# A change to a kernel

A Trainium2 kernel in raw Bass for eight cores. Each change is traced through the code before it is run; then its result is given, and at the end why.

## The inputs

From the reference program:

~~~python
kernel_name = 'mk_recurrent_d1_jaxref_2048_3717c6'
~~~

The reference program's inputs, by name, type and shape, before any split over the cores:

~~~text
L0_attn_x: float32 [4, 4096, 2048]
L0_attn_nu_log: float32 [256]
L0_attn_theta_log: float32 [256]
L0_attn_B_re: float32 [256, 2048]
L0_attn_B_im: float32 [256, 2048]
L0_attn_C_re: float32 [2048, 256]
L0_attn_C_im: float32 [2048, 256]
L0_attn_D: float32 [2048]
L0_ffn_w_router: float32 [2048]
L0_ffn_b_router: float32 []
L0_ffn_norm1_w: float32 [2048]
L0_ffn_wv: float32 [2048, 2048]
L0_ffn_bv: float32 [2048]
L0_ffn_wo: float32 [2048, 2048]
L0_ffn_norm2_w: float32 [2048]
L0_ffn_w_gate: float32 [2048, 5632]
L0_ffn_w_up: float32 [2048, 5632]
L0_ffn_w_down: float32 [5632, 2048]
~~~

## The kernel

This version passes the check below. Parts that the changes do not touch are left out, as marked.

~~~python
import numpy as np
import contextlib
import concourse.bass as bass
import concourse.mybir as mybir
from concourse.bass_utils import run_bass_kernel_spmd
F32 = mybir.dt.float32
BF16 = mybir.dt.bfloat16
U8 = mybir.dt.uint8
AL = mybir.AluOpType
AF = mybir.ActivationFunctionType
D = 2048
NK = 16
T = 2048
TS = 1024
NSUB = 2
FFC = 44
NG = 2
NR = 5
NWT = 32 + 2 * FFC + 3 * NK
L = 512
NCH = T // L
INV_D = float(np.float32(1.0 / D))
TWOPI = float(np.float32(2 * np.pi))
PI = float(np.pi)
C_NU, C_TH, C_MAG, C_COS, C_SIN = 0, 2, 4, 6, 8
C_S1, C_S2 = 10, 12
C_SW = 14
C_GR, C_GIM = 16, 18
C_BS = 20
C_T1, C_GAM = 24, 26
C_WR, C_WI = 28, 30
STARTS = [3, 6, 9, 12, 14, 16, 19, 21]
def stream_tile(w):
    if w < 64:
        return w % 32
    return 32 + (w - 64) % (NWT - 32)
def w_p3(s, e):
    return 32 * s + e
def w_p4(s, d):
    return 32 * s + NK + d
def w_p5(s, j):
    return 64 + (NWT - 32) * s + 2 * j
def w_p6(s, d):
    return 64 + (NWT - 32) * s + 2 * FFC + 3 * d
def unit_bank(u):
    return u % 4 if u < 32 else (u - 32) % 6
def gu_pair(s, n):
    return n % 3 if s == 0 else (n + 2) % 4
def dn_bank(d):
    return 4 if d % 2 == 0 else 0
def xh_no(s, d):
    if s == 0:
        return d if d < 8 else None
    return None if 4 <= d < 10 else 8 + d if d < 4 else 2 + d
def hsq_no(s, d):
    return 32 + NK * s + d
R_START = 24
def u_units(c):
    return 3 * c if c < NCH else 3 * NCH + 2 * (c - NCH)
def build_nc():
    nc = bass.Bass("TRN2", target_bir_lowering=False)
    xT = nc.dram_tensor("xT", [D, T], F32, kind="ExternalInput")
    xNB = nc.dram_tensor("xNB", [D, T], F32, kind="ExternalInput")
    wst = nc.dram_tensor("wst", [NWT, 128, 2048], F32, kind="ExternalInput")
    Bcat = nc.dram_tensor("Bcat", [128, NK * 512], F32, kind="ExternalInput")
    vparams = nc.dram_tensor("vparams", [128, 64], F32, kind="ExternalInput")
    router_w = nc.dram_tensor("router_w", [128, 16], F32, kind="ExternalInput")
    lru_in = nc.dram_tensor("lru_in", [128, 4], F32, kind="ExternalInput")
    brouter = nc.dram_tensor("brouter", [128, 1], F32, kind="ExternalInput")
    cmask = nc.dram_tensor("cmask", [128, 1], F32, kind="ExternalInput")
    out_d = nc.dram_tensor("out", [D, T], F32, kind="ExternalOutput")
    hsp = nc.dram_tensor("hspill", [D, T], F32)
    rowsp = nc.dram_tensor("rowspill", [2 * NSUB, TS], F32)
    m_bc = nc.alloc_sbuf_tensor("m_bc", [128, T], F32)
    r_bc = nc.alloc_sbuf_tensor("r_bc", [128, T], F32)
    rr1_bc = nc.alloc_sbuf_tensor("rr1_bc", [128, T], F32)
    mask_bc = nc.alloc_sbuf_tensor("mask_bc", [128, T], U8)
    Hbf = nc.alloc_sbuf_tensor("Hbf", [128, 4 * T], BF16)
    vp = nc.alloc_sbuf_tensor("vp", [128, 64], F32)
    small = nc.alloc_sbuf_tensor("small", [128, 32], F32)
    ones_f = nc.alloc_sbuf_tensor("ones_f", [128, 128], F32)
    ones_bf = nc.alloc_sbuf_tensor("ones_bf", [128, 128], BF16)
    negones_bf = nc.alloc_sbuf_tensor("negones_bf", [128, 1], BF16)
    cmask_sb = nc.alloc_sbuf_tensor("cmask_sb", [128, 1], F32)
    br_sb = nc.alloc_sbuf_tensor("br_sb", [128, 1], F32)
    sw_sb = nc.alloc_sbuf_tensor("sw_sb", [128, 16], F32)
    tm = nc.alloc_sbuf_tensor("tm", [128, 80], F32)
    sw_t = nc.alloc_sbuf_tensor("sw_t", [128, 16], F32)
    arena = nc.alloc_sbuf_tensor("arena", [128, 164 * 256], F32)
    arena_bf = arena.ap().bitcast(BF16)
    def arF(off_kb, cols):
        return arena[:, off_kb * 256:off_kb * 256 + cols]
    def arB(off_kb, cols):
        return arena_bf[:, off_kb * 512:off_kb * 512 + cols]
    ps = [nc.alloc_psum_tensor("ps%d" % i, [128, 512], F32) for i in range(8)]
    x0 = [arF(4 * k, TS) for k in range(NK)]
    v_pl = [Hbf[:, e * TS:(e + 1) * TS] if e < 8 else arB(2 * e, TS) for e in range(NK)]
    h2_pl = [arB(32 + 2 * k, TS) for k in range(NK)]
    h1_pl = [arB(64 + 2 * k, TS) for k in range(NK)]
    ff_pl = [arB(2 * j if j < 16 else 96 + 2 * (j - 16) if j < 28 else 64 + 2 * (j - 28), TS)
             for j in range(FFC)]
    xl = [arF(o, TS) for o in (96, 100, 0, 4, 8, 12)]
    hr0 = [arF(104, TS), arF(108, TS)]
    accS = arF(104, TS)
    rowQ = arF(112, TS)
# ... lines 106 to 108 left out
    t5 = [arF(140, 512), arF(142, 512)]
# ... lines 110 to 126 left out
    es = contextlib.ExitStack()
    def sem(name):
        return es.enter_context(nc.semaphore(name))
    small_in = sem("small_in")
    x0_in = [sem("x0_in%d" % i) for i in range(NK)]
    xl_in = [sem("xl_in%d" % i) for i in range(6)]
    rt_in = [sem("rt_in0"), sem("rt_in1")]
    xh_in = [sem("xh_in%d" % i) for i in range(4)]
# ... lines 135 to 140 left out
    tm_in = sem("tm_in")
    row_out = sem("row_out")
    bc_in = sem("bc_in")
# ... lines 144 to 150 left out
    acc_rdy = sem("acc_rdy")
    st_acc = sem("st_acc")
    sm_mm = sem("sm_mm")
    m_rdy = sem("m_rdy")
    row_cp = sem("row_cp")
    tm_var = sem("tm_var")
    tm_root = sem("tm_root")
    w_sum = sem("w_sum")
    s2_mm = sem("s2_mm")
    rt_acc = sem("rt_acc")
    r_mm = sem("r_mm")
    mask_rdy = sem("mask_rdy")
    xl_sub = sem("xl_sub")
    h1_rdy = sem("h1_rdy")
    p_mm = sem("p_mm")
    p_ev = sem("p_ev")
    v_rdy = sem("v_rdy")
    hsq_rdy = sem("hsq_rdy")
    hsq_mm = sem("hsq_mm")
# ... lines 170 to 191 left out
    def smc(c, w=1):
        return small[:, c:c + w]
    def o_tile(s, d):
        if xh_no(s, d) is None:
            return x0[d] if s == 0 else xl[(2 * NK + d - 4) % 6]
        return xh[xh_no(s, d) % 4]
    def spill_sem(s, d):
        if xh_no(s, d) is None:
            return (spilled_x0, 128) if s == 0 else (spilled_xl[d - 4], 16)
        return spilled[xh_no(s, d) % 4], 16 * (xh_no(s, d) // 4 + 1)
    def tensor(E):
        def weights(w):
            E.wait_ge(w_in[w % NR], 16 * (w // NR + 1))
            return ring[w % NR]
        def square_sum(n, bank, first, last):
            E.wait_ge(hsq_rdy, n + 1)
            for q in range(2):
                mm = E.matmul(ps[bank + q][:, :], ones_bf[:, :], hsq[n % 2][:, q * 512:(q + 1) * 512],
                              start=first, stop=last)
            mm.then_inc(hsq_mm, 1)
        def x_sum(s):
            E.wait_ge(acc_rdy, s + 1)
            for q in range(2):
                E.matmul(ps[6 + q][:, :], ones_f[:, :], accS[:, q * 512:(q + 1) * 512],
                         start=True, stop=True).then_inc(sm_mm, 1)
        def u_pair(c, pr):
            buf = xc[xc_buf[c]]
            E.wait_ge(u_ev, u_units(c) + (1 if c < NCH else 0) + pr)
            for i in range(2):
                for k in range(NK):
                    if i == 0 and k % 4 == 0:
                        E.wait_ge(xc_in[xc_buf[c]][k // 4], 16 * xc_use[c])
                    p = k * 512 + (pr + 2 * i) * 128
                    mm = E.matmul(ps[6 + i][:, :], bcat[:, p:p + 128], buf[:, k * L:(k + 1) * L],
                                  start=k == 0, stop=k == NK - 1)
            mm.then_inc(u_mm, 1)
# ... lines 228 to 240 left out
        def b_sums():
            E.wait_ge(b_in, 16)
            for pl in range(4):
                for k in range(NK):
                    p = k * 512 + pl * 128
                    mm = E.matmul(ps[6][:, pl:pl + 1], bcat[:, p:p + 128], negones_bf[:, :],
                                  start=k == 0, stop=k == NK - 1)
            mm.then_inc(bs_mm, 1)
        E.wait_ge(ones_set, 1)
        for k in range(NK):
            square_sum(k, 4, k == 0, k == NK - 1)
        x_sum(0)
        for s in range(NSUB):
            for e in range(NK):
                wt = weights(w_p3(s, e))
                for q in range(2):
                    u = 64 * s + 2 * e + q
                    if u >= 4:
                        E.wait_ge(p_ev, u - 3 if s == 0 else u - 5)
                    for k in range(NK):
                        if e == 0 and q == 0:
                            E.wait_ge(h1_rdy, NK * s + k + 1)
                        mm = E.matmul(ps[unit_bank(u)][:, :], wt[:, k * 128:(k + 1) * 128],
                                      h1_pl[k][:, q * 512:(q + 1) * 512], start=k == 0, stop=k == NK - 1)
                    mm.then_inc(p_mm, 1)
                if s == 0 and e >= 1:
                    if e == 1:
                        E.wait_ge(row_cp, 1)
                    square_sum(NK + e - 1, 4, e == 1, False)
                if s == 1 and e < 2:
                    square_sum(hsq_no(0, NK - 2 + e), 6, False, e == 1)
            for d in range(NK):
                wt = weights(w_p4(s, d))
                for q in range(2):
                    u = 64 * s + 32 + 2 * d + q
                    if s == 0 and d == 0:
                        E.wait_ge(p_ev, u - 3)
                    elif s == 0 and d == 2:
                        E.wait_ge(row_cp, 2)
                    else:
                        E.wait_ge(p_ev, u - 5)
                    for e in range(NK):
                        if d == 0:
                            E.wait_ge(v_rdy, 32 * s + 2 * e + q + 1)
                        mm = E.matmul(ps[unit_bank(u)][:, :], wt[:, e * 128:(e + 1) * 128],
                                      v_pl[e][:, q * 512:(q + 1) * 512], start=e == 0, stop=e == NK - 1)
                    mm.then_inc(p_mm, 1)
                if s == 0 and d == 0:
                    square_sum(2 * NK - 1, 4, False, True)
                    x_sum(1)
                if d >= 2:
                    if d == 2 and s == 0:
                        E.wait_ge(m_rdy, 2)
                    elif d == 2:
                        E.wait_ge(rms_dve, 1)
# ... lines 296 to 379 left out
    def vector(E):
        def decay_part(step):
            E.wait_ge(act_set, [1, 2, 4, 5][step])
            if step == 0:
                E.tensor_single_scalar(smc(C_S2, 2), smc(C_S2, 2), 0.0, AL.max)
                E.drain()
                E.tensor_tensor(smc(C_MAG, 2), smc(C_S2, 2), smc(C_S1, 2), AL.add).then_inc(dve_set, 1)
            elif step == 1:
                E.tensor_tensor(smc(C_GAM, 2), smc(C_MAG, 2), smc(C_MAG, 2), AL.mult)
                E.drain()
                E.tensor_scalar(smc(C_GAM, 2), smc(C_GAM, 2), -1.0, 1.0, AL.mult, AL.add)
                E.drain()
                E.tensor_single_scalar(smc(C_GAM, 2), smc(C_GAM, 2), 0.0, AL.max).then_inc(dve_set, 1)
            elif step == 2:
                for i in range(8):
                    E.tensor_single_scalar(smc(C_S2, 2), smc(C_S1, 2), PI, AL.is_gt)
                    E.drain()
                    E.scalar_tensor_tensor(smc(C_S1, 2), smc(C_S2, 2), -TWOPI, smc(C_S1, 2), AL.mult, AL.add)
                    E.drain()
                E.sem_inc(dve_set, 1)
            else:
                E.tensor_tensor(smc(C_COS, 2), smc(C_S2, 2), smc(C_S2, 2), AL.mult)
                E.drain()
                E.tensor_scalar(smc(C_COS, 2), smc(C_COS, 2), -2.0, 1.0, AL.mult, AL.add)
                E.drain()
        def mean_of(s):
            for q in range(2):
                cc = s * TS + q * 512
                E.wait_ge(sm_mm, 2 * s + q + 1)
                mm = E.tensor_single_scalar(m_bc[:, cc:cc + 512], ps[6 + q][:, :], INV_D, AL.mult)
            mm.then_inc(m_rdy, 1)
            E.drain()
        M, Q = tm[:, 0:8], tm[:, 8:16]
        var, t0, rv = tm[:, 24:32], tm[:, 32:40], tm[:, 48:56]
        rc, rc2 = tm[:, 56:64], tm[:, 64:72]
        def token_var(s):
            E.wait_ge(tm_in, 32 * (s + 1))
            E.tensor_tensor(t0, M, M, AL.mult)
            E.drain()
            E.scalar_tensor_tensor(var, Q, INV_D, t0, AL.mult, AL.subtract)
            E.drain()
            E.tensor_single_scalar(t0, var, 1e-5, AL.add)
            E.drain()
            E.reciprocal(rc, t0)
            E.drain()
            E.tensor_tensor(rv, var, rc, AL.mult)
            E.drain()
            E.tensor_single_scalar(rv, rv, 1e-6, AL.add)
            E.drain()
            E.reciprocal(t0, rv)
            E.drain()
            E.tensor_tensor(rc2, t0, rc, AL.mult).then_inc(tm_var, 1)
        def router_acc(t):
            k, acc = t % NK, xh[2 + t // NK]
            E.wait_ge(rt_in[t % 2], 16 * (t // 2 + 1))
            if k == 0:
                E.tensor_single_scalar(acc, xh[t % 2], sw_sb[:, 0:1], AL.mult).then_inc(rt_acc, 1)
            else:
                E.scalar_tensor_tensor(acc, xh[t % 2], sw_sb[:, k:k + 1], acc, AL.mult, AL.add).then_inc(rt_acc, 1)
            E.drain()
        def router_mask(s):
# ... lines 441 to 449 left out
            for q in range(2):
                cs = slice(s * TS + q * 512, s * TS + (q + 1) * 512)
                mm = E.tensor_single_scalar(mask_bc[:, cs], pT[q], br_sb[:, 0:1], AL.is_lt)
            mm.then_inc(mask_rdy, 1)
        def h1_sub(s, k):
            if s == 0:
                E.tensor_tensor(x0[k], x0[k], m_bc[:, 0:TS], AL.subtract).then_inc(xl_sub, 1)
            else:
                n = NK + k
                E.wait_ge(xl_in[n % 6], 16 * (n // 6 + 1))
                E.tensor_tensor(xl[n % 6], xl[n % 6], m_bc[:, TS:2 * TS], AL.subtract).then_inc(xl_sub, 1)
        def rms_of(s):
            E.wait_ge(hsq_mm, hsq_no(s, NK))
            for q in range(2):
                E.tensor_scalar(rms2[s][:, q * 512:(q + 1) * 512], ps[6 + q][:, :], INV_D, 1e-6, AL.mult, AL.add)
            E.drain()
            E.reciprocal(rms2[s][:, 0:512], rms2[s][:, 0:512])
            E.reciprocal(rms2[s][:, 512:1024], rms2[s][:, 512:1024])
            E.drain().then_inc(rms_dve, 1)
        def h2_scale(s, i):
            if s == 1:
                E.wait_ge(hr_in[2], 16 * (i + 1))
                E.tensor_tensor(hr1, hr1, rms2[1], AL.mult).then_inc(h2_tt, 1)
                return
            buf = hr0[i % 2]
            src = x0[NK - 1 - i] if i < 8 else buf
            if i >= 8:
                E.wait_ge(hr_in[i % 2], 16 * ((i - 8) // 2 + 1))
            elif i >= 2:
                E.wait_ge(h2_rdy, i - 1)
            E.tensor_tensor(buf, src, rms2[0], AL.mult).then_inc(h2_tt, 1)
# ... lines 481 to 514 left out
        def chunk_turn():
            a, b, c, d = tab[:, re_end], tab[:, im_end], tab[:, re_one], tab[:, im_one]
            E.tensor_tensor(smc(C_WR, 2), a, c, AL.mult)
            E.tensor_tensor(smc(C_S1, 2), b, d, AL.mult)
            E.tensor_tensor(smc(C_WI, 2), a, d, AL.mult)
            E.tensor_tensor(smc(C_S2, 2), b, c, AL.mult)
            E.drain()
            E.tensor_tensor(smc(C_WR, 2), smc(C_WR, 2), smc(C_S1, 2), AL.subtract)
            E.tensor_tensor(smc(C_WI, 2), smc(C_WI, 2), smc(C_S2, 2), AL.add)
            E.drain()
            E.tensor_single_scalar(smc(C_WI, 2), smc(C_WI, 2), -1.0, AL.mult)
            E.drain()
        def nb_var_of(c):
            E.wait_ge(u_mm, u_units(c) + 1)
            E.tensor_single_scalar(nbm, ps[6][:, :], INV_D, AL.mult)
            E.drain()
            E.tensor_tensor(pT[0], nbm, nbm, AL.mult)
            E.drain()
            E.scalar_tensor_tensor(nbr, ps[7][:, :], INV_D, pT[0], AL.mult, AL.subtract).then_inc(u_ev, 1)
            E.drain()
            E.tensor_single_scalar(nbr, nbr, 1e-5, AL.add)
            E.drain()
            E.reciprocal(nbr, nbr)
            E.drain().then_inc(nb_var, 1)
# ... lines 539 to 551 left out
        def turn(g):
            ur, ui, cr, ci = upl[2 * g], upl[2 * g + 1], cpl[2 * g], cpl[2 * g + 1]
            E.tensor_tensor(pT[0], ur, Rre[g], AL.mult)
            E.tensor_tensor(cr, ui, Rim[g], AL.mult)
            E.tensor_tensor(pT[1], ur, Rim[g], AL.mult)
            E.tensor_tensor(ci, ui, Rre[g], AL.mult)
            E.drain()
            E.tensor_tensor(cr, pT[0], cr, AL.subtract)
            E.tensor_tensor(ci, pT[1], ci, AL.add)
            E.drain()
# ... lines 562 to 595 left out
        E.memset(ones_bf[:, :], 1.0)
        E.memset(negones_bf[:, :], -1.0)
        E.drain().then_inc(ones_set, 1)
        for k in range(NK):
            E.wait_ge(x0_in[k], 16)
            if k == 0:
                continue
            E.tensor_tensor(accS, x0[0] if k == 1 else accS, x0[k], AL.add)
            E.drain()
            if k % 2 == 1 and k < 9:
                decay_part(k // 2)
        E.sem_inc(acc_rdy, 1)
        mean_of(0)
        for k in range(NK):
            h1_sub(0, k)
            if k == 8:
                token_var(0)
        E.wait_ge(bc_in, 32)
        for s in range(NSUB):
            c0 = s * TS
            for e in range(NK):
                if s == 1 and e == 0:
                    E.wait_ge(bc_in, 64)
                for q in range(2):
                    n = 32 * s + 2 * e + q
                    u = 64 * s + 2 * e + q
                    cc = c0 + q * 512
                    E.wait_ge(p_mm, u + 1)
                    if n >= 2:
                        E.wait_ge(v_rdy, n - 1)
                    E.tensor_tensor(t5[q], ps[unit_bank(u)][:, :], rr1_bc[:, cc:cc + 512],
                                    AL.mult).then_inc(p_ev, 1)
                if s == 0:
                    E.wait_ge(xl_in[e % 6], 16 * (e // 6 + 1))
                    if e == 0:
                        E.tensor_copy(accS, xl[0]).then_inc(st_acc, 1)
                    else:
                        E.tensor_tensor(accS, accS, xl[e % 6], AL.add).then_inc(st_acc, 1)
                    E.drain()
                if s == 1 and e == 2:
                    rms_of(0)
                    E.wait_ge(rms_rdy, 1)
# ... lines 638 to 644 left out
            for d in range(NK):
                u = 64 * s + 32 + 2 * d
                if s == 0 and d == 1:
                    mean_of(1)
                xt = o_tile(s, d)
                n = xh_no(s, d)
                if s == 1 or n is not None:
                    if n is None:
                        m = 2 * NK + d - 4
                        E.wait_ge(xl_in[m % 6], 16 * (m // 6 + 1))
                    else:
                        E.wait_ge(xh_in[n % 4], 16 * (n // 4 + 1))
                    E.tensor_tensor(xt, xt, m_bc[:, c0:c0 + TS], AL.subtract)
                    E.drain()
                E.tensor_tensor(xt, xt, r_bc[:, c0:c0 + TS], AL.mult)
                E.drain()
                for q in range(2):
                    E.wait_ge(p_mm, u + q + 1)
                    E.tensor_tensor(xt[:, q * 512:(q + 1) * 512], xt[:, q * 512:(q + 1) * 512],
                                    ps[unit_bank(u + q)][:, :], AL.add).then_inc(p_ev, 1)
                if s == 0 and d >= 1:
                    h1_sub(1, d - 1)
                    if d == NK - 1:
                        h1_sub(1, d)
                    if d == 6:
                        token_var(1)
                if s == 1 and d < 4:
                    h2_scale(0, 12 + d)
                if s == 1 and d == 4:
# ... lines 674 to 759 left out
    def scalar(E):
        def decay_part(step):
            if step == 0:
                E.activation(smc(C_S1, 2), smc(C_NU, 2), AF.Abs)
                E.drain()
                E.activation(smc(C_S1, 2), smc(C_S1, 2), AF.Exp, bias=0.0, scale=-1.0)
                E.drain()
                E.activation(smc(C_S1, 2), smc(C_S1, 2), AF.Ln, bias=1.0, scale=1.0)
                E.copy(smc(C_S2, 2), smc(C_NU, 2))
                E.drain().then_inc(act_set, 1)
            elif step == 1:
                E.wait_ge(dve_set, 1)
                E.activation(smc(C_MAG, 2), smc(C_MAG, 2), AF.Exp, bias=0.0, scale=1.0)
                E.drain()
                E.activation(smc(C_MAG, 2), smc(C_MAG, 2), AF.Exp, bias=0.0, scale=-1.0).then_inc(act_set, 1)
                E.activation(smc(C_TH, 2), smc(C_TH, 2), AF.Exp, bias=0.0, scale=1.0)
                E.drain()
            elif step == 2:
                E.wait_ge(dve_set, 2)
                E.activation(smc(C_GAM, 2), smc(C_GAM, 2), AF.Sqrt, bias=0.0, scale=1.0).then_inc(act_set, 1)
                E.copy(smc(C_S1, 2), smc(C_TH, 2)).then_inc(act_set, 1)
            else:
                E.wait_ge(dve_set, 3)
                E.activation(smc(C_SIN, 2), smc(C_S1, 2), AF.Sin, bias=0.0, scale=1.0)
                E.activation(smc(C_S2, 2), smc(C_S1, 2), AF.Sin, bias=0.0, scale=0.5)
                E.drain().then_inc(act_set, 1)
        def square(n, src):
            if n >= 2:
                E.wait_ge(hsq_mm, n - 1)
            E.activation(hsq[n % 2], src, AF.Square, bias=0.0, scale=1.0).then_inc(hsq_rdy, 1)
        def rows_out(row, bank):
            E.copy(row[0:1, 0:512], ps[bank][0:1, :])
            E.copy(row[0:1, 512:1024], ps[bank + 1][0:1, :]).then_inc(row_cp, 1)
        def token_root(s):
            E.wait_ge(tm_var, s + 1)
            E.activation(tm[:, 56:72], tm[:, 56:72], AF.Sqrt, bias=0.0, scale=1.0).then_inc(tm_root, 1)
        def h1_scale(s, k):
            E.wait_ge(xl_sub, NK * s + k + 1)
            if s == 1:
                E.wait_ge(p_mm, 32)
            E.activation(h1_pl[k], x0[k] if s == 0 else xl[(NK + k) % 6], AF.Identity, bias=0.0,
                         scale=vp[:, 16 + k:16 + k + 1]).then_inc(h1_rdy, 1)
        def hr_load(s, i):
            if s == 0:
                k = NK - 1 - i
                E.wait_ge(*spill_sem(0, k))
                E.wait_ge(h2_rdy, i - 1)
                E.dma_start(out=hr0[i % 2], in_=hsp[k * 128:(k + 1) * 128, 0:TS]).then_inc(hr_in[i % 2], 16)
            else:
                E.wait_ge(*spill_sem(1, i))
                E.wait_ge(h2_rdy, NK + i)
                E.dma_start(out=hr1, in_=hsp[i * 128:(i + 1) * 128, TS:2 * TS]).then_inc(hr_in[2], 16)
        def h2_cast(s, i):
            n = NK * s + i
            k = NK - 1 - i if s == 0 else i
            if s == 0 and i == 0:
                E.wait_ge(spilled_x0, 128)
            E.wait_ge(h2_tt, n + 1)
            E.activation(h2_pl[k], hr0[i % 2] if s == 0 else hr1, AF.Identity, bias=0.0,
                         scale=vp[:, 32 + k:32 + k + 1]).then_inc(h2_rdy, 1)
        def nb_square(c, k):
            n = NK * c + k
            buf = xc[xc_buf[c]]
            if k % 4 == 0:
                E.wait_ge(xc_in[xc_buf[c]][k // 4], 16 * xc_use[c])
            if k >= 8:
                E.wait_ge(nsq_mm, (NK - 1) * c + k - 7)
            elif c >= 1:
                E.wait_ge(u_mm, u_units(c - 1) + 1)
            E.activation(sqr[k % 8], buf[:, k * L:(k + 1) * L], AF.Square, bias=0.0, scale=1.0).then_inc(nsq_rdy, 1)
        E.wait_ge(small_in, 80)
        for k in range(NK):
            if k % 2 == 0 and k < 8:
                decay_part(k // 2)
            E.wait_ge(x0_in[k], 16)
            square(k, x0[k])
        E.wait_ge(hsq_mm, NK)
        rows_out(rowQ, 4)
        for k in range(NK):
            h1_scale(0, k)
            if k == 10:
                token_root(0)
        for s in range(NSUB):
            for e in range(NK):
                for q in range(2):
                    u = 64 * s + 2 * e + q
                    E.wait_ge(p_ev, u + 1)
                    E.activation(v_pl[e][:, q * 512:(q + 1) * 512], t5[q], AF.Identity,
                                 bias=vp[:, 48 + e:48 + e + 1], scale=1.0).then_inc(v_rdy, 1)
                if s == 0:
                    E.wait_ge(xl_in[e % 6], 16 * (e // 6 + 1))
                    square(NK + e, xl[e % 6])
                if s == 1 and e == 2:
                    E.wait_ge(rms_dve, 1)
                    E.activation(rms2[0], rms2[0], AF.Sqrt, bias=0.0, scale=1.0).then_inc(rms_rdy, 1)
# ... lines 855 to 858 left out
            for d in range(NK):
# ... lines 860 to 864 left out
                if s == 0 and d >= 1:
                    h1_scale(1, d - 1)
                    if d == NK - 1:
                        h1_scale(1, d)
                    if d == 7:
                        token_root(1)
                if s == 1 and d < 4:
                    h2_cast(0, 12 + d)
                    if d < 2:
# ... lines 874 to 910 left out
    def sync(E):
        def rows_of(t, k, s):
            return t[k * 128:(k + 1) * 128, s * TS:(s + 1) * TS]
        def xl_load(n):
            if n >= NK + 6:
                E.wait_ge(h1_rdy, n - 5)
            elif n >= 6:
                E.wait_ge(st_acc, n - 5)
                E.wait_ge(hsq_rdy, NK + n - 5)
            elif n >= 2:
                E.wait_ge(h1_rdy, NK)
            E.dma_start(out=xl[n % 6], in_=rows_of(xT, n % NK if n < 2 * NK else n - 2 * NK + 4, 1)
                        ).then_inc(xl_in[n % 6], 16)
        def xh_load(s, d):
            n = xh_no(s, d)
            if n >= 4:
                prev = [(t, k) for t in range(2) for k in range(NK) if xh_no(t, k) == n - 4][0]
                E.wait_ge(spilled[n % 4], 16 * (n // 4))
                E.wait_ge(hsq_rdy, hsq_no(*prev) + 1)
            E.dma_start(out=xh[n % 4], in_=rows_of(xT, d, s)).then_inc(xh_in[n % 4], 16)
        def to_tokens(s):
            E.wait_ge(m_rdy, s + 1)
            E.wait_ge(row_cp, s + 1)
            E.dma_start(out=tm[:, 0:8], in_=m_bc[0:1, s * TS:(s + 1) * TS]).then_inc(tm_in, 16)
            E.dma_start(out=tm[:, 8:16], in_=rowQ[0:1, :]).then_inc(tm_in, 16)
        def to_rows(s):
            E.wait_ge(tm_root, s + 1)
            for i in range(2):
                E.dma_start(out=rowsp[2 * s + i].rearrange("(p j) -> p j", j=8),
                            in_=tm[:, 56 + 8 * i:64 + 8 * i]).then_inc(row_out, 16)
            E.wait_ge(row_out, 32 * (s + 1))
            cs = slice(s * TS, (s + 1) * TS)
            E.dma_start(out=rr1_bc[:, cs], in_=rowsp[2 * s + 1:2 * s + 2, :].broadcast_to([128, TS])
                        ).then_inc(bc_in, 16)
            E.dma_start(out=r_bc[:, cs], in_=rowsp[2 * s:2 * s + 1, :].broadcast_to([128, TS])
                        ).then_inc(bc_in, 16)
        E.dma_start(out=vp[:, :], in_=vparams.ap()).then_inc(small_in, 16)
        E.dma_start(out=small[:, 0:4], in_=lru_in.ap()).then_inc(small_in, 16)
        E.dma_start(out=sw_sb[:, :], in_=router_w.ap()).then_inc(small_in, 16)
        E.dma_start(out=br_sb[:, :], in_=brouter.ap()).then_inc(small_in, 16)
        E.dma_start(out=cmask_sb[:, :], in_=cmask.ap()).then_inc(small_in, 16)
        for k in range(NK):
            E.dma_start(out=x0[k], in_=rows_of(xT, k, 0)).then_inc(x0_in[k], 16)
        for n in range(2):
            xl_load(n)
        for d in range(3):
            xh_load(0, d)
        to_tokens(0)
        to_rows(0)
        for n in range(2, NK + 6):
            xl_load(n)
        for s in range(NSUB):
            for d in range(NK):
# ... lines 964 to 971 left out
                if s == 1 or d < 8:
                    E.wait_ge(p_ev, 64 * s + 32 + 2 * d + 2)
                    E.dma_start(out=rows_of(hsp, d, s), in_=o_tile(s, d)).then_inc(spill_sem(s, d)[0], 16)
                if s == 0 and d == 4:
                    to_tokens(1)
                if s == 0 and d == 9:
                    to_rows(1)
                if s == 0 and 1 <= d < NK - 5:
                    xl_load(NK + d + 5)
            if s == 0:
# ... lines 982 to 986 left out
        def x6_load(s, d):
            if NK * s + d >= 2:
                E.wait_ge(ep_done, 2 * (NK * s + d - 2) + 2)
            E.dma_start(out=xh[d % 2], in_=rows_of(xT, d, s)).then_inc(x6_in[d % 2], 16)
        def h6_load(s, d):
            n = NK * s + d
            if n >= 2:
                E.wait_ge(stored[d % 2], 16 * (n // 2))
            E.dma_start(out=xh[2 + d % 2], in_=rows_of(hsp, d, s)).then_inc(h6_in[d % 2], 16)
# ... lines 996 to 1017 left out
    def gpsimd(E):
        def b_load():
            E.wait_ge(p_mm, 96)
            E.dma_start(out=bcat, in_=Bcat.ap()).then_inc(b_in, 16)
        def chunk_load(c):
# ... lines 1023 to 1038 left out
            for i in range(4):
                E.dma_start(out=buf[:, 4 * i:4 * i + 4, :],
                            in_=src[:, 4 * i:4 * i + 4, cc:cc + L]).then_inc(xc_in[xc_buf[c]][i], 16)
        for w in range(64 + 2 * (NWT - 32)):
            if w >= NR:
                used = w - NR
                i = (used - 64) % (NWT - 32)
                s = (used - 64) // (NWT - 32)
# ... lines 1047 to 1071 left out
_CACHE = {}
# ... lines 1073 to 1096 left out
    def col16(v):
        return np.ascontiguousarray(np.asarray(v, f32).reshape(NK, 128).T)
    vparams = np.zeros((128, 64), f32)
# ... lines 1100 to 1117 left out
        m.update(xT=xs, xNB=xnb, cmask=cm)
        in_maps.append(m)
    return in_maps
def kernel(**inputs):
    in_maps = _pack_inputs(inputs)
    if "nc" not in _CACHE:
        _CACHE["nc"] = build_nc()
    nc = _CACHE["nc"]
    res = run_bass_kernel_spmd(nc, in_maps, core_ids=list(range(8)))
    out = np.empty((4, 4096, D), np.float32)
    for c in range(8):
        b, half = c // 2, c % 2
        out[b, half * T:(half + 1) * T, :] = res.results[c]["out"].T
    return out
~~~

## The check

Each version is built for the chip and then run in the instruction-level simulator with its race detector on. The run must end, and the outputs must be finite and agree with the reference within bounds. A version can fail by a data race, a semaphore race, a deadlock, NaN or inf, wrong values, a read of memory that it has not written, or a refusal by the build. The simulator fills memory that was never written with NaN and refuses most reads of bytes that still belong to an earlier tile.

## Change 1, to the kernel above

~~~diff
--- before.py
+++ after.py
@@ -43,7 +43,21 @@
 def w_p6(s, d):
     return 64 + (NWT - 32) * s + 2 * FFC + 3 * d
 def unit_bank(u):
-    return u % 4 if u < 32 else (u - 32) % 6
+    if u < 7:
+        return [0, 1, 2, 3, 6, 4, 5][u]
+    return [0, 1, 2, 3, 6][(u - 7) % 5] if u < 32 else (u - 32) % 6
+def unit_ahead(u):
+    return max(w for w in range(u) if unit_bank(w) == unit_bank(u))
+DVE_CAST = [2, 5, 8, 11, 14]
+NCA = NK - len(DVE_CAST)
+def act_casts(k):
+    return k + 1 - dve_casts(k)
+def dve_casts(k):
+    return len([t for t in DVE_CAST if t <= k])
+def st_tiles(e):
+    if e < 3:
+        return []
+    return [e - 3] if e < 13 else [2 * e - 16, 2 * e - 15]
 def gu_pair(s, n):
     return n % 3 if s == 0 else (n + 2) % 4
 def dn_bank(d):
@@ -70,7 +84,7 @@
     cmask = nc.dram_tensor("cmask", [128, 1], F32, kind="ExternalInput")
     out_d = nc.dram_tensor("out", [D, T], F32, kind="ExternalOutput")
     hsp = nc.dram_tensor("hspill", [D, T], F32)
-    rowsp = nc.dram_tensor("rowspill", [2 * NSUB, TS], F32)
+    rowsp = nc.dram_tensor("rowspill", [2, TS], F32)
     m_bc = nc.alloc_sbuf_tensor("m_bc", [128, T], F32)
     r_bc = nc.alloc_sbuf_tensor("r_bc", [128, T], F32)
     rr1_bc = nc.alloc_sbuf_tensor("rr1_bc", [128, T], F32)
@@ -86,6 +100,8 @@
     sw_sb = nc.alloc_sbuf_tensor("sw_sb", [128, 16], F32)
     tm = nc.alloc_sbuf_tensor("tm", [128, 80], F32)
     sw_t = nc.alloc_sbuf_tensor("sw_t", [128, 16], F32)
+    w1n = tm.ap().bitcast(BF16)[:, 112:112 + 2 * NK]
+    cpair, negc = tm[:, 24:26], tm[:, 0:NK]
     arena = nc.alloc_sbuf_tensor("arena", [128, 164 * 256], F32)
     arena_bf = arena.ap().bitcast(BF16)
     def arF(off_kb, cols):
@@ -127,6 +143,7 @@
     es = contextlib.ExitStack()
     def sem(name):
         return es.enter_context(nc.semaphore(name))
+    vp_in = sem("vp_in")
     small_in = sem("small_in")
     x0_in = [sem("x0_in%d" % i) for i in range(NK)]
     xl_in = [sem("xl_in%d" % i) for i in range(6)]
@@ -155,6 +172,14 @@
     row_cp = sem("row_cp")
     tm_var = sem("tm_var")
     tm_root = sem("tm_root")
+    w1_set = sem("w1_set")
+    c_mm = sem("c_mm")
+    c_rd = sem("c_rd")
+    var_rdy = sem("var_rdy")
+    rr_dve = sem("rr_dve")
+    rr_rdy = sem("rr_rdy")
+    r_dve = sem("r_dve")
+    r_rdy = sem("r_rdy")
     w_sum = sem("w_sum")
     s2_mm = sem("s2_mm")
     rt_acc = sem("rt_acc")
@@ -162,6 +187,7 @@
     mask_rdy = sem("mask_rdy")
     xl_sub = sem("xl_sub")
     h1_rdy = sem("h1_rdy")
+    h1_dve = sem("h1_dve")
     p_mm = sem("p_mm")
     p_ev = sem("p_ev")
     v_rdy = sem("v_rdy")
@@ -246,39 +272,64 @@
                     mm = E.matmul(ps[6][:, pl:pl + 1], bcat[:, p:p + 128], negones_bf[:, :],
                                   start=k == 0, stop=k == NK - 1)
             mm.then_inc(bs_mm, 1)
+        def c_sum(e, wt):
+            for k in range(NK):
+                mm = E.matmul(ps[7][:, 2 * e:2 * e + 2], wt[:, k * 128:(k + 1) * 128], w1n[:, 2 * k:2 * k + 2],
+                              start=k == 0, stop=k == NK - 1)
+            mm.then_inc(c_mm, 1)
         E.wait_ge(ones_set, 1)
+        E.wait_ge(w1_set, 1)
+        first = [weights(w_p3(0, e)) for e in range(2)]
+        for e in range(2):
+            c_sum(e, first[e])
         for k in range(NK):
+            if k in DVE_CAST:
+                E.wait_ge(h1_dve, dve_casts(k))
+            else:
+                E.wait_ge(h1_rdy, act_casts(k))
+            for u in range(4):
+                mm = E.matmul(ps[unit_bank(u)][:, :], first[u // 2][:, k * 128:(k + 1) * 128],
+                              h1_pl[k][:, u % 2 * 512:(u % 2 + 1) * 512], start=k == 0, stop=k == NK - 1)
+                if k == NK - 1:
+                    mm.then_inc(p_mm, 1)
             square_sum(k, 4, k == 0, k == NK - 1)
+        E.wait_ge(c_rd, 2)
         x_sum(0)
         for s in range(NSUB):
-            for e in range(NK):
+            for e in range(2 if s == 0 else 0, NK):
                 wt = weights(w_p3(s, e))
+                if s == 0:
+                    if e == 2:
+                        E.wait_ge(m_rdy, 1)
+                    E.wait_ge(c_rd, e)
+                    c_sum(e, wt)
                 for q in range(2):
                     u = 64 * s + 2 * e + q
-                    if u >= 4:
-                        E.wait_ge(p_ev, u - 3 if s == 0 else u - 5)
+                    if u in (5, 6):
+                        E.wait_ge(var_rdy, u - 4)
+                    elif u >= 7:
+                        E.wait_ge(p_ev, unit_ahead(u) + 1)
                     for k in range(NK):
-                        if e == 0 and q == 0:
-                            E.wait_ge(h1_rdy, NK * s + k + 1)
+                        if s == 1 and e == 0 and q == 0:
+                            E.wait_ge(h1_rdy, NCA + k + 1)
                         mm = E.matmul(ps[unit_bank(u)][:, :], wt[:, k * 128:(k + 1) * 128],
                                       h1_pl[k][:, q * 512:(q + 1) * 512], start=k == 0, stop=k == NK - 1)
                     mm.then_inc(p_mm, 1)
-                if s == 0 and e >= 1:
-                    if e == 1:
-                        E.wait_ge(row_cp, 1)
-                    square_sum(NK + e - 1, 4, e == 1, False)
+                if s == 0 and e >= 4:
+                    for t in st_tiles(e - 1):
+                        if t == 0:
+                            E.wait_ge(p_ev, 7)
+                        square_sum(NK + t, 4, t == 0, False)
                 if s == 1 and e < 2:
                     square_sum(hsq_no(0, NK - 2 + e), 6, False, e == 1)
             for d in range(NK):
                 wt = weights(w_p4(s, d))
                 for q in range(2):
                     u = 64 * s + 32 + 2 * d + q
-                    if s == 0 and d == 0:
-                        E.wait_ge(p_ev, u - 3)
-                    elif s == 0 and d == 2:
-                        E.wait_ge(row_cp, 2)
+                    if s == 0 and d == 2:
+                        E.wait_ge(row_cp, 1)
                     else:
-                        E.wait_ge(p_ev, u - 5)
+                        E.wait_ge(p_ev, unit_ahead(u) + 1)
                     for e in range(NK):
                         if d == 0:
                             E.wait_ge(v_rdy, 32 * s + 2 * e + q + 1)
@@ -286,7 +337,9 @@
                                       v_pl[e][:, q * 512:(q + 1) * 512], start=e == 0, stop=e == NK - 1)
                     mm.then_inc(p_mm, 1)
                 if s == 0 and d == 0:
+                    square_sum(2 * NK - 2, 4, False, False)
                     square_sum(2 * NK - 1, 4, False, True)
+                    E.wait_ge(p_ev, 32)
                     x_sum(1)
                 if d >= 2:
                     if d == 2 and s == 0:
@@ -409,11 +462,38 @@
                 mm = E.tensor_single_scalar(m_bc[:, cc:cc + 512], ps[6 + q][:, :], INV_D, AL.mult)
             mm.then_inc(m_rdy, 1)
             E.drain()
+        def norms_of_first():
+            for q in range(2):
+                cs = slice(q * 512, (q + 1) * 512)
+                E.tensor_tensor(rowQ[:, cs], m_bc[:, cs], m_bc[:, cs], AL.mult)
+                E.drain()
+                if q == 0:
+                    E.wait_ge(hsq_mm, NK)
+                E.scalar_tensor_tensor(r_bc[:, cs], ps[4 + q][:, :], INV_D, rowQ[:, cs],
+                                       AL.mult, AL.subtract).then_inc(var_rdy, 1)
+                E.drain()
+                E.tensor_scalar(rr1_bc[:, cs], r_bc[:, cs], 1.0 + 1e-6, 1e-11, AL.mult, AL.add)
+                E.drain()
+                E.reciprocal(rr1_bc[:, cs], rr1_bc[:, cs]).then_inc(rr_dve, 1)
+        def scale_of_first():
+            for q in range(2):
+                cs = slice(q * 512, (q + 1) * 512)
+                E.tensor_single_scalar(r_bc[:, cs], r_bc[:, cs], 1e-5, AL.add)
+            E.drain()
+            for q in range(2):
+                cs = slice(q * 512, (q + 1) * 512)
+                E.reciprocal(r_bc[:, cs], r_bc[:, cs]).then_inc(r_dve, 1)
+        def c_read(e):
+            E.wait_ge(c_mm, e + 1)
+            E.tensor_copy(cpair, ps[7][:, 2 * e:2 * e + 2]).then_inc(c_rd, 1)
+            E.drain()
+            E.tensor_tensor(negc[:, e:e + 1], cpair[:, 0:1], cpair[:, 1:2], AL.add)
+            E.drain()
         M, Q = tm[:, 0:8], tm[:, 8:16]
         var, t0, rv = tm[:, 24:32], tm[:, 32:40], tm[:, 48:56]
         rc, rc2 = tm[:, 56:64], tm[:, 64:72]
-        def token_var(s):
-            E.wait_ge(tm_in, 32 * (s + 1))
+        def token_var():
+            E.wait_ge(tm_in, 32)
             E.tensor_tensor(t0, M, M, AL.mult)
             E.drain()
             E.scalar_tensor_tensor(var, Q, INV_D, t0, AL.mult, AL.subtract)
@@ -451,13 +531,10 @@
                 cs = slice(s * TS + q * 512, s * TS + (q + 1) * 512)
                 mm = E.tensor_single_scalar(mask_bc[:, cs], pT[q], br_sb[:, 0:1], AL.is_lt)
             mm.then_inc(mask_rdy, 1)
-        def h1_sub(s, k):
-            if s == 0:
-                E.tensor_tensor(x0[k], x0[k], m_bc[:, 0:TS], AL.subtract).then_inc(xl_sub, 1)
-            else:
-                n = NK + k
-                E.wait_ge(xl_in[n % 6], 16 * (n // 6 + 1))
-                E.tensor_tensor(xl[n % 6], xl[n % 6], m_bc[:, TS:2 * TS], AL.subtract).then_inc(xl_sub, 1)
+        def h1_sub(k):
+            n = NK + k
+            E.wait_ge(xl_in[n % 6], 16 * (n // 6 + 1))
+            E.tensor_tensor(xl[n % 6], xl[n % 6], m_bc[:, TS:2 * TS], AL.subtract).then_inc(xl_sub, 1)
         def rms_of(s):
             E.wait_ge(hsq_mm, hsq_no(s, NK))
             for q in range(2):
@@ -596,26 +673,30 @@
         E.memset(ones_bf[:, :], 1.0)
         E.memset(negones_bf[:, :], -1.0)
         E.drain().then_inc(ones_set, 1)
+        E.wait_ge(vp_in, 16)
+        E.tensor_single_scalar(w1n[:, 0:2 * NK:2], vp[:, 16:32], -1.0, AL.mult)
+        E.drain()
+        E.scalar_tensor_tensor(w1n[:, 1:2 * NK:2], vp[:, 16:32], -1.0, w1n[:, 0:2 * NK:2], AL.mult, AL.subtract)
+        E.drain().then_inc(w1_set, 1)
         for k in range(NK):
             E.wait_ge(x0_in[k], 16)
-            if k == 0:
-                continue
-            E.tensor_tensor(accS, x0[0] if k == 1 else accS, x0[k], AL.add)
-            E.drain()
-            if k % 2 == 1 and k < 9:
-                decay_part(k // 2)
+            if k in DVE_CAST:
+                E.tensor_single_scalar(h1_pl[k], x0[k], vp[:, 16 + k:17 + k], AL.mult).then_inc(h1_dve, 1)
+            if k >= 1:
+                E.tensor_tensor(accS, x0[0] if k == 1 else accS, x0[k], AL.add)
+                E.drain()
         E.sem_inc(acc_rdy, 1)
+        for e in range(2):
+            c_read(e)
         mean_of(0)
-        for k in range(NK):
-            h1_sub(0, k)
-            if k == 8:
-                token_var(0)
-        E.wait_ge(bc_in, 32)
+        norms_of_first()
         for s in range(NSUB):
             c0 = s * TS
             for e in range(NK):
                 if s == 1 and e == 0:
-                    E.wait_ge(bc_in, 64)
+                    E.wait_ge(bc_in, 32)
+                if s == 0 and e >= 2:
+                    c_read(e)
                 for q in range(2):
                     n = 32 * s + 2 * e + q
                     u = 64 * s + 2 * e + q
@@ -623,15 +704,28 @@
                     E.wait_ge(p_mm, u + 1)
                     if n >= 2:
                         E.wait_ge(v_rdy, n - 1)
-                    E.tensor_tensor(t5[q], ps[unit_bank(u)][:, :], rr1_bc[:, cc:cc + 512],
-                                    AL.mult).then_inc(p_ev, 1)
+                    if s == 0:
+                        E.scalar_tensor_tensor(t5[q], m_bc[:, cc:cc + 512], negc[:, e:e + 1],
+                                               ps[unit_bank(u)][:, :], AL.mult, AL.add)
+                        E.drain()
+                        if e == 0:
+                            E.wait_ge(rr_rdy, q + 1)
+                        E.tensor_tensor(t5[q], t5[q], rr1_bc[:, cc:cc + 512], AL.mult).then_inc(p_ev, 1)
+                    else:
+                        E.tensor_tensor(t5[q], ps[unit_bank(u)][:, :], rr1_bc[:, cc:cc + 512],
+                                        AL.mult).then_inc(p_ev, 1)
                 if s == 0:
-                    E.wait_ge(xl_in[e % 6], 16 * (e // 6 + 1))
-                    if e == 0:
-                        E.tensor_copy(accS, xl[0]).then_inc(st_acc, 1)
-                    else:
-                        E.tensor_tensor(accS, accS, xl[e % 6], AL.add).then_inc(st_acc, 1)
-                    E.drain()
+                    for t in st_tiles(e):
+                        E.wait_ge(xl_in[t % 6], 16 * (t // 6 + 1))
+                        if t == 0:
+                            E.tensor_copy(accS, xl[0]).then_inc(st_acc, 1)
+                        else:
+                            E.tensor_tensor(accS, accS, xl[t % 6], AL.add).then_inc(st_acc, 1)
+                        E.drain()
+                    if e == 4:
+                        scale_of_first()
+                    if e in (6, 8, 10, 12):
+                        decay_part(e // 2 - 3)
                 if s == 1 and e == 2:
                     rms_of(0)
                     E.wait_ge(rms_rdy, 1)
@@ -648,14 +742,15 @@
                     mean_of(1)
                 xt = o_tile(s, d)
                 n = xh_no(s, d)
-                if s == 1 or n is not None:
-                    if n is None:
-                        m = 2 * NK + d - 4
-                        E.wait_ge(xl_in[m % 6], 16 * (m // 6 + 1))
-                    else:
-                        E.wait_ge(xh_in[n % 4], 16 * (n // 4 + 1))
-                    E.tensor_tensor(xt, xt, m_bc[:, c0:c0 + TS], AL.subtract)
-                    E.drain()
+                if s == 0 and d == 0:
+                    E.wait_ge(r_rdy, 2)
+                if n is not None:
+                    E.wait_ge(xh_in[n % 4], 16 * (n // 4 + 1))
+                elif s == 1:
+                    m = 2 * NK + d - 4
+                    E.wait_ge(xl_in[m % 6], 16 * (m // 6 + 1))
+                E.tensor_tensor(xt, xt, m_bc[:, c0:c0 + TS], AL.subtract)
+                E.drain()
                 E.tensor_tensor(xt, xt, r_bc[:, c0:c0 + TS], AL.mult)
                 E.drain()
                 for q in range(2):
@@ -663,11 +758,11 @@
                     E.tensor_tensor(xt[:, q * 512:(q + 1) * 512], xt[:, q * 512:(q + 1) * 512],
                                     ps[unit_bank(u + q)][:, :], AL.add).then_inc(p_ev, 1)
                 if s == 0 and d >= 1:
-                    h1_sub(1, d - 1)
+                    h1_sub(d - 1)
                     if d == NK - 1:
-                        h1_sub(1, d)
+                        h1_sub(d)
                     if d == 6:
-                        token_var(1)
+                        token_var()
                 if s == 1 and d < 4:
                     h2_scale(0, 12 + d)
                 if s == 1 and d == 4:
@@ -790,12 +885,12 @@
         def rows_out(row, bank):
             E.copy(row[0:1, 0:512], ps[bank][0:1, :])
             E.copy(row[0:1, 512:1024], ps[bank + 1][0:1, :]).then_inc(row_cp, 1)
-        def token_root(s):
-            E.wait_ge(tm_var, s + 1)
+        def token_root():
+            E.wait_ge(tm_var, 1)
             E.activation(tm[:, 56:72], tm[:, 56:72], AF.Sqrt, bias=0.0, scale=1.0).then_inc(tm_root, 1)
         def h1_scale(s, k):
-            E.wait_ge(xl_sub, NK * s + k + 1)
             if s == 1:
+                E.wait_ge(xl_sub, k + 1)
                 E.wait_ge(p_mm, 32)
             E.activation(h1_pl[k], x0[k] if s == 0 else xl[(NK + k) % 6], AF.Identity, bias=0.0,
                          scale=vp[:, 16 + k:16 + k + 1]).then_inc(h1_rdy, 1)
@@ -827,18 +922,16 @@
             elif c >= 1:
                 E.wait_ge(u_mm, u_units(c - 1) + 1)
             E.activation(sqr[k % 8], buf[:, k * L:(k + 1) * L], AF.Square, bias=0.0, scale=1.0).then_inc(nsq_rdy, 1)
-        E.wait_ge(small_in, 80)
+        E.wait_ge(vp_in, 16)
         for k in range(NK):
-            if k % 2 == 0 and k < 8:
-                decay_part(k // 2)
             E.wait_ge(x0_in[k], 16)
+            if k not in DVE_CAST:
+                h1_scale(0, k)
             square(k, x0[k])
-        E.wait_ge(hsq_mm, NK)
-        rows_out(rowQ, 4)
-        for k in range(NK):
-            h1_scale(0, k)
-            if k == 10:
-                token_root(0)
+        for q in range(2):
+            cs = slice(q * 512, (q + 1) * 512)
+            E.wait_ge(rr_dve, q + 1)
+            E.activation(rr1_bc[:, cs], rr1_bc[:, cs], AF.Sqrt, bias=0.0, scale=1.0).then_inc(rr_rdy, 1)
         for s in range(NSUB):
             for e in range(NK):
                 for q in range(2):
@@ -847,8 +940,17 @@
                     E.activation(v_pl[e][:, q * 512:(q + 1) * 512], t5[q], AF.Identity,
                                  bias=vp[:, 48 + e:48 + e + 1], scale=1.0).then_inc(v_rdy, 1)
                 if s == 0:
-                    E.wait_ge(xl_in[e % 6], 16 * (e // 6 + 1))
-                    square(NK + e, xl[e % 6])
+                    for t in st_tiles(e):
+                        E.wait_ge(xl_in[t % 6], 16 * (t // 6 + 1))
+                        square(NK + t, xl[t % 6])
+                    if e == 5:
+                        for q in range(2):
+                            cs = slice(q * 512, (q + 1) * 512)
+                            E.wait_ge(r_dve, q + 1)
+                            E.activation(r_bc[:, cs], r_bc[:, cs], AF.Sqrt, bias=0.0, scale=1.0).then_inc(r_rdy, 1)
+                        E.wait_ge(small_in, 64)
+                    if e in (6, 8, 10, 12):
+                        decay_part(e // 2 - 3)
                 if s == 1 and e == 2:
                     E.wait_ge(rms_dve, 1)
                     E.activation(rms2[0], rms2[0], AF.Sqrt, bias=0.0, scale=1.0).then_inc(rms_rdy, 1)
@@ -867,7 +969,7 @@
                     if d == NK - 1:
                         h1_scale(1, d)
                     if d == 7:
-                        token_root(1)
+                        token_root()
                 if s == 1 and d < 4:
                     h2_cast(0, 12 + d)
                     if d < 2:
@@ -913,12 +1015,15 @@
             return t[k * 128:(k + 1) * 128, s * TS:(s + 1) * TS]
         def xl_load(n):
             if n >= NK + 6:
-                E.wait_ge(h1_rdy, n - 5)
+                E.wait_ge(h1_rdy, NCA + n - 5 - NK)
             elif n >= 6:
                 E.wait_ge(st_acc, n - 5)
                 E.wait_ge(hsq_rdy, NK + n - 5)
             elif n >= 2:
-                E.wait_ge(h1_rdy, NK)
+                E.wait_ge(h1_rdy, act_casts(NK - 1))
+                E.wait_ge(h1_dve, dve_casts(NK - 1))
+                E.wait_ge(hsq_rdy, NK)
+                E.wait_ge(acc_rdy, 1)
             E.dma_start(out=xl[n % 6], in_=rows_of(xT, n % NK if n < 2 * NK else n - 2 * NK + 4, 1)
                         ).then_inc(xl_in[n % 6], 16)
         def xh_load(s, d):
@@ -928,35 +1033,30 @@
                 E.wait_ge(spilled[n % 4], 16 * (n // 4))
                 E.wait_ge(hsq_rdy, hsq_no(*prev) + 1)
             E.dma_start(out=xh[n % 4], in_=rows_of(xT, d, s)).then_inc(xh_in[n % 4], 16)
-        def to_tokens(s):
-            E.wait_ge(m_rdy, s + 1)
-            E.wait_ge(row_cp, s + 1)
-            E.dma_start(out=tm[:, 0:8], in_=m_bc[0:1, s * TS:(s + 1) * TS]).then_inc(tm_in, 16)
+        def to_tokens():
+            E.wait_ge(m_rdy, 2)
+            E.wait_ge(row_cp, 1)
+            E.dma_start(out=tm[:, 0:8], in_=m_bc[0:1, TS:2 * TS]).then_inc(tm_in, 16)
             E.dma_start(out=tm[:, 8:16], in_=rowQ[0:1, :]).then_inc(tm_in, 16)
-        def to_rows(s):
-            E.wait_ge(tm_root, s + 1)
+        def to_rows():
+            E.wait_ge(tm_root, 1)
             for i in range(2):
-                E.dma_start(out=rowsp[2 * s + i].rearrange("(p j) -> p j", j=8),
+                E.dma_start(out=rowsp[i].rearrange("(p j) -> p j", j=8),
                             in_=tm[:, 56 + 8 * i:64 + 8 * i]).then_inc(row_out, 16)
-            E.wait_ge(row_out, 32 * (s + 1))
-            cs = slice(s * TS, (s + 1) * TS)
-            E.dma_start(out=rr1_bc[:, cs], in_=rowsp[2 * s + 1:2 * s + 2, :].broadcast_to([128, TS])
-                        ).then_inc(bc_in, 16)
-            E.dma_start(out=r_bc[:, cs], in_=rowsp[2 * s:2 * s + 1, :].broadcast_to([128, TS])
-                        ).then_inc(bc_in, 16)
-        E.dma_start(out=vp[:, :], in_=vparams.ap()).then_inc(small_in, 16)
+            E.wait_ge(row_out, 32)
+            E.dma_start(out=rr1_bc[:, TS:2 * TS], in_=rowsp[1:2, :].broadcast_to([128, TS])).then_inc(bc_in, 16)
+            E.dma_start(out=r_bc[:, TS:2 * TS], in_=rowsp[0:1, :].broadcast_to([128, TS])).then_inc(bc_in, 16)
+        E.dma_start(out=vp[:, :], in_=vparams.ap()).then_inc(vp_in, 16)
+        for k in range(NK):
+            E.dma_start(out=x0[k], in_=rows_of(xT, k, 0)).then_inc(x0_in[k], 16)
+        for n in range(2):
+            xl_load(n)
         E.dma_start(out=small[:, 0:4], in_=lru_in.ap()).then_inc(small_in, 16)
         E.dma_start(out=sw_sb[:, :], in_=router_w.ap()).then_inc(small_in, 16)
         E.dma_start(out=br_sb[:, :], in_=brouter.ap()).then_inc(small_in, 16)
         E.dma_start(out=cmask_sb[:, :], in_=cmask.ap()).then_inc(small_in, 16)
-        for k in range(NK):
-            E.dma_start(out=x0[k], in_=rows_of(xT, k, 0)).then_inc(x0_in[k], 16)
-        for n in range(2):
-            xl_load(n)
         for d in range(3):
             xh_load(0, d)
-        to_tokens(0)
-        to_rows(0)
         for n in range(2, NK + 6):
             xl_load(n)
         for s in range(NSUB):
@@ -973,9 +1073,9 @@
                     E.wait_ge(p_ev, 64 * s + 32 + 2 * d + 2)
                     E.dma_start(out=rows_of(hsp, d, s), in_=o_tile(s, d)).then_inc(spill_sem(s, d)[0], 16)
                 if s == 0 and d == 4:
-                    to_tokens(1)
+                    to_tokens()
                 if s == 0 and d == 9:
-                    to_rows(1)
+                    to_rows()
                 if s == 0 and 1 <= d < NK - 5:
                     xl_load(NK + d + 5)
             if s == 0:
@@ -1040,6 +1140,8 @@
                 E.dma_start(out=buf[:, 4 * i:4 * i + 4, :],
                             in_=src[:, 4 * i:4 * i + 4, cc:cc + L]).then_inc(xc_in[xc_buf[c]][i], 16)
         for w in range(64 + 2 * (NWT - 32)):
+            if 2 <= w < NR:
+                E.wait_ge(x0_in[4 * w - 1], 16)
             if w >= NR:
                 used = w - NR
                 i = (used - 64) % (NWT - 32)
~~~

### Trace

1. The hunks, in order.
   - `unit_bank`, `unit_ahead`, `DVE_CAST`, `st_tiles`: new bank and tile maps.
   - `rowsp` shrinks to 2 rows; `w1n`, `cpair`, `negc` are views of `tm`.
   - Semaphores: `vp_in`, `w1_set`, `c_mm`, `c_rd`, `var_rdy`, `rr_dve`, `rr_rdy`, `r_dve`, `r_rdy`, `h1_dve`.
   - PE: `c_sum` into bank 7; units 0 to 3 run inside the square-sum loop; new waits and square-sum places.
   - DVE: `norms_of_first`, `scale_of_first`, `c_read`, single-use `token_var`, s=1-only `h1_sub`, corrected `t5`, moved `decay_part`, subtraction for all d.
   - ACT: early `h1_scale`, square roots of rr1 and r, moved squares and decay.
   - Sync: new `xl_load` waits, second-half-only token and row DMAs, `vp_in` split off, small loads later.
   - GpSimd: weights 2 to 4 wait on `x0_in`.

2. Banks. Units 0..6 take 0,1,2,3,6,4,5; 7..11 take 0,1,2,3,6; 31 gives (24%5)=4, bank 6. Unit 7 waits `unit_ahead(7)+1` = 1; unit 12 (bank 0, previous 7) waits 8; unit 32 (bank 0, previous 27) waits 28; unit 35 (bank 3, previous 30) waits 31; unit 64 (bank 2, previous 58) waits 59, the old u-5. For s=0, `p_ev` sits on the second DVE op, after the PSUM-reading op and a drain, so it covers the read.

3. Can units 4, 5 and 6 hit banks still in use? Bank 6 holds `x_sum(0)`; at e=2 `E.wait_ge(m_rdy, 1)` follows both mean reads. Banks 4 and 5 hold squares; units 5 and 6 wait `var_rdy` 1 and 2, set by the instructions that read `ps[4]` and `ps[5]`. The second square group begins with t=0 after `p_ev` 7, so unit 6 is evacuated. Its bank 4/5 result is protected at unit 36 by `row_cp` 1. The `rows_out` call for it lies among omitted lines; the count 1 agrees with the removal of the first call.

4. Bank 7. `x_sum(0)` waits `c_rd` 2; `c_sum(e)` for e≥2 waits `c_rd` e, so read e-1 precedes write e; `x_sum(1)` waits `p_ev` 32, after `c_read(15)`. What of the first two? PE issues `c_sum(0)` and `c_sum(1)` back to back, while `c_read(0)` waits only `c_mm` 1. No printed semaphore orders the read of columns 0:2 against the write of columns 2:4, and they share a bank. The Trainium skill's PSUM page says a TensorE write and a VectorE read in one bank and quadrant at the same time collide, disjoint columns included. The bytes do not overlap. In time, `c_read(0)` comes after all sixteen `x0_in` waits (8 MiB) and the chained adds, while `c_sum(1)` needs weight tiles 0 and 1, which are not held back behind x0, and `w1_set`. Its 16 two-column matmuls end long before. Simultaneous access is improbable; a detector working by order and whole bank would still object. This remains open as the main risk.

5. Does `start` in `c_sum(1)` destroy columns 0:2? `first_mm` clears bits, not data, over the bank; the values stay readable. Each group finishes before the next starts, so no partial sum is lost.

6. Operands. `w1n` is bf16 columns 112:144 of `tm`, f32 columns 56:72; `negc` 0:16, `cpair` 24:26. `w1n` holds -w rounded and the residual (-w minus that), written before `w1_set`, which PE waits. `token_var` reuses 56:72 at d=6, after DVE has met `c_mm` 16. The DMA into 0:16 waits `m_rdy` 2, after every `negc` read. Starts are element aligned. The new two-tensor DVE operations take at most one input from PSUM.

7. Arithmetic. negc = -Σ w·W, so `m*negc + ps` is the projection of the centred tile. The old chain gives 1/((var·rc+1e-6)(var+1e-5)) = 1/(var(1+1e-6)+1e-11) under the root; `1.0 + 1e-6, 1e-11` match. Square sums use a 128-wide ones matrix, so every partition has the row value that `r_bc` needs. `x0[8..15]` no longer centred early: the d loop now subtracts for every d. That closes.

8. h1 counts. NCA = 11. k=2: `h1_dve` 1; k=3: `act_casts` = 4-1 = 3; k=15: 16-5 = 11. For s=1, `NCA+k+1`. `xl_load(22)` waits 11+22-5-16 = 12, the cast of tile 0 of s=1; n=37 waits 27 = 11+16. All agree.

9. Overwrites of x0. `xl[2..5]` lie on `x0[0..3]`; the load waits all ACT casts, all DVE casts, `hsq_rdy` 16 and `acc_rdy` 1: every reader. `v_pl[8..]` overlies `x0[4..7]`, read only before `acc_rdy`, while those writes follow later `p_ev`. `accS` is rewritten at e=3, after `sm_mm` 2 was met.

10. Cycles among PE, ACT and DVE? e=3: tile 0; e=12: tile 9; e=13: 10,11; e=15: 14,15. PE sums `st_tiles(e-1)` after the units of e. ACT's square of tile 11 at e=13 needs tile 9 summed, done by PE at e=13 after units 26, 27, whose waits are `p_ev` 22 and 23. Tile 13 needs 11, PE e=14; tile 15 needs 13, PE e=15. Tiles 14, 15 are summed after units 32, 33, which need `v_rdy` up to 32, issued by ACT before those squares. No cycle. `c_read(e)` needs `c_sum(e)`, which needs `c_rd` e from the previous read: also forward only.

11. norms and roots. ACT waits `rr_dve` after its squares; DVE waits `hsq_mm` 16, fed by those squares; DVE uses rr1 after `rr_rdy`. DVE scales r at e=4, ACT roots it at e=5, DVE reads it at d=0 after `r_rdy` 2. `rowQ` is now written on all partitions as scratch; the layout lines beside it are omitted, but it is a full-plane view already.

12. Decay and small loads. ACT waits `small_in` 64 (four loads of 16) at e=5 before step 0 at e=6. Steps alternate through `act_set` 1,2,4,5 and `dve_set` 1,2,3 in the old order, ending at e=12. DVE readers of `sw_sb` follow through `act_set`. `vp` readers on both engines wait `vp_in`.

13. Weighing. Nothing forces wrong values or a hang. The riskiest access is `c_read(0)` beside `c_sum(1)`: no semaphore closes it, only distinct columns and a wide separation in time. Every other new access has a printed wait, such as `E.wait_ge(c_rd, e)`. The forecast is a narrow pass, with a bank conflict as the failure if one comes.

Verdict before the run: it passes the check (chance of passing: 60 in 100).

### Result

The version failed with a data race.

~~~text
PsumBankConflict: PSUM bank conflict (core 0): DVE READ(ps7) and the earlier PE WRITE(ps7) both use PSUM bank 7, partitions 0-31, and nothing orders them: the earlier instruction is PE instruction #32 and engine DVE is only synchronized with PE instructions through #16.
Prior Instruction I-81 :  PE Matmult out=[dt.float32@ps7_set+2:[[512, 128], [1, 2]]] in=[dt.bfloat16@tm_set+142:[[160, 128], [1, 2]], dt.bfloat16@arena_set+77696:[[83968, 128], [1, 128]]] start_tensor_calc=False stop_tensor_calc=True tile_size=(128, 128) tile_position=(0, 0)  update:S[c_mm]++1
Current Instruction I-13124 : DVE TensorCopy out=[dt.float32@tm_set+24:[[80, 128], [1, 2]]] in=[dt.float32@ps7_set:[[512, 128], [1, 2]]]  update:S[c_rd]++1
~~~

## Trying a fix

Step 4 found it: PE #32, I-81, closes `c_sum(1)` at `ps7_set+2`; DVE I-13124 is `c_read(0)`, synchronized only through #16, the end of `c_sum(0)`. Making both early reads wait for `c_mm` 2 orders them without holding PE; later pairs already alternate.

~~~diff
--- before.py
+++ after.py
@@ -485,5 +485,5 @@
                 E.reciprocal(r_bc[:, cs], r_bc[:, cs]).then_inc(r_dve, 1)
         def c_read(e):
-            E.wait_ge(c_mm, e + 1)
+            E.wait_ge(c_mm, max(e + 1, 2))
             E.tensor_copy(cpair, ps[7][:, 2 * e:2 * e + 2]).then_inc(c_rd, 1)
             E.drain()
~~~

Both first reads now follow the whole of `c_sum(1)`, and the next writers of bank 7, `x_sum(0)` and `c_sum(2)`, wait for `c_rd` 2. PE reaches `c_mm` 2 needing only `ones_set`, `w1_set` and weight tiles 0 and 1, so no cycle arises. Reads from e = 2 on keep their counts. The remaining risk is a second fault hidden by this early stop, likely in left-out lines or the moved scratch and small loads. Chance of passing: 80 in 100.

The patched version passed the check.

The run confirms that waiting for `c_mm` 2 closes the reported race and that no second fault lay behind it in the simulator; the patched version was not run on a chip. The patch cures the fault by a real order. It gives up only the chance for `c_read(0)` to start before `c_sum(1)` has ended. Making `c_sum(1)` wait for `c_rd` 1 would order the pair too, but it would hold PE until `c_read(0)`, which comes after the `x0_in` waits and the adds.

## Why change 1 failed

The rule is in the message and in the Trainium skill's PSUM page: a TensorE write and a VectorE access to one bank and quadrant must be ordered, disjoint columns included. Before the change these column sums did not exist.

By that page, overlapping accesses raise an error and mostly give the reader wrong data. The read also follows the `x0_in` waits and 15 chained adds, which makes an overlap less likely but does not exclude it.

The trace in hindsight. Step 4 found the pair and wrote that "No printed semaphore orders the read of columns 0:2 against the write of columns 2:4", then left it open because "Simultaneous access is improbable". Step 13 turned that into a pass. The check ran with a race detector, so a missing order was decisive however far apart the times looked.

Step 13's "Nothing forces wrong values or a hang" did not bear on a race. The timing argument also lacked support, so step 4's "end long before" was not shown: `first` waits for weight tiles 0 and 1 before either sum, and no printed line bounds their arrival against the vector engine's adds. If they land after those adds, `c_read(0)` is released just as `c_sum(1)` runs. The patched version does not depend on that timing.

Step 9's placements hold, but its phrase "read only before `acc_rdy`" is too broad: that semaphore covers the vector engine's reads, while the scalar engine's casts and squares of those tiles are ordered before its own `v_pl` writes through `hsq_rdy`, the vector engine's wait for `hsq_mm` 16 and the later `p_ev`.

To carry over. When several matmul groups are packed into one PSUM bank and another engine reads them group by group, check that each read waits for every group already issued to that bank, or that the next group waits for the read. Distinct columns and a long gap in time do not order a bank.
